# Causal linear-attention layer with a routed eight-expert gated MLP

A Trainium2 kernel in raw Bass, and a series of changes to it. Each change is traced through the code, then its result is given.

The kernel walks through 16 blocks of 256 rows for two batch entries, four tiles of 128 tokens a block. Each engine has its own instruction stream, and only semaphore counts, awaited through `reach` or a plain `wait_ge`, order the streams against each other. While PE, ACT and DVE run the eight experts of one block, the attention steps of the next block are threaded between them by the 28 slots of `STEPS`; block 0 uses `FIRST_STEPS`. Attention products share `att_ps` in two halves chosen by the parity of a step's number, and PE waits for the `READ_OUT` entry two numbers back before it rewrites a half. Operands of the projections and of the experts are split into a high part written by ACT and a low part written by DVE.

## The inputs

The reference program's inputs, by name, type and shape:

~~~text
L0_attn_hidden_states: float32 [2, 4096, 256]
L0_attn_Wq: float32 [256, 256]
L0_attn_Wk: float32 [256, 256]
L0_attn_Wv: float32 [256, 256]
L0_attn_Wo: float32 [256, 256]
L0_attn_norm_w: float32 [32]
L0_ffn_Wg: float32 [8, 256, 256]
L0_ffn_Wu: float32 [8, 256, 256]
L0_ffn_Wd: float32 [8, 256, 256]
L0_ffn_Wr: float32 [256, 8]
L0_ffn_temperature: float32 [1]
~~~

## The kernel

This version passes the check below. Parts that the changes do not touch are left out, as marked.

~~~python
import math
from contextlib import ExitStack
import concourse.bass as bass
from concourse import mybir
B, S, HID = 2, 4096, 256
H, D = 8, 32
E, INNER = 8, 256
P = 128
KT = HID // P
HG = H * D // P
HPG = H // HG
MT = INNER // P
ROWS = 256
BLOCKS = S // ROWS
TILES = B * ROWS // P
TOK = TILES * P
VA = D + 1
C = 64
PAIR = 2 * VA
LN_EPS = 1e-5
RMS_EPS = 1e-5
DENOM_EPS = 1.0
CENTER = 1.0 / math.e
LOWER = 0.5 - math.log(4.0 / 3.0)
UPPER = 0.5
TINY = 1e-8
STEPS = [
    [("xt", 0), ("xt", 1)],
    [("kv", 0)],
    [("q", 0), ("q", 1)],
    [("kv", 1), ("kt", 0)],
    [("su", 0), ("s", 0)],
    [("keep_x1",)],
    [("kt", 1)],
    [("o", 0), ("su", 1)],
    [("norm_stats", 0), ("s", 1)],
    [],
    [("norm_apply", 0)],
    [("o", 1)],
    [("ot", 0)],
    [("norm_stats", 1)],
    [("wo", 0)],
    [("norm_apply", 1), ("ln2_stats", 0)],
    [("ot", 1), ("ln2_apply", 0)],
    [("wo", 1), ("ln2_add", 0), ("ln3_stats", 0)],
    [("ln2_stats", 1)],
    [("ln3_apply", 0)],
    [("ft", 0), ("ln2_apply", 1)],
    [("ln2_add", 1), ("ln3_stats", 1)],
    [],
    [("ln3_apply", 1)],
    [("ft", 1)],
    [],
    [("ft_out", 0), ("ft_out", 1)],
    [],
]
FIRST_STEPS = [
    [("xt", 0), ("xt", 1)],
    [("kv", 0), ("q", 0)],
    [("q", 1), ("kt", 0)],
    [("su", 0), ("s", 0)],
    [("kv", 1)],
    [("o", 0), ("kt", 1)],
    [("su", 1)],
    [("s", 1), ("norm_stats", 0)],
    [],
    [("o", 1), ("norm_apply", 0)],
    [("ot", 0), ("norm_stats", 1)],
    [("wo", 0)],
    [("norm_apply", 1), ("ln2_stats", 0)],
    [("ot", 1)],
    [("ln2_apply", 0)],
    [("wo", 1), ("ln2_add", 0), ("ln3_stats", 0)],
    [("ln2_stats", 1)],
    [("ln3_apply", 0), ("ln2_apply", 1)],
    [("ft", 0), ("ln2_add", 1), ("ln3_stats", 1)],
    [("ft_out", 0)],
    [("ln3_apply", 1)],
    [("ft", 1)],
    [("ft_out", 1)],
    [],
]
FIRST_WARM = {("kv", 0): 4, ("s", 0): 1, ("kv", 1): 2, ("s", 1): 3, ("o", 1): 4, ("ot", 0): 4, ("wo", 0): 5, ("ot", 1): 5,
              ("wo", 1): 4, ("ft", 0): 10, ("ft", 1): 14}
ROUTER = ("r",)
def psum_steps(steps):
    return [s for after in steps for s in after
            if s[0] in ("xt", "q", "kv", "kt", "s", "o", "su", "ot", "wo", "ft")] + [ROUTER]
PSUM_STEPS, FIRST_PSUM_STEPS = psum_steps(STEPS), psum_steps(FIRST_STEPS)
N_PSUM = len(PSUM_STEPS)
def build_program(nc, x, wq_t, wkv_t, wo_t, norm_w, wg, wu, wd, wr, temperature, out):
    f32, f32r = mybir.dt.float32, mybir.dt.float32r
    ALU, ACT, AX = mybir.AluOpType, mybir.ActivationFunctionType, mybir.AxisListType
    ctx = ExitStack()
    with ctx:
        def sb(name, shape, dt=f32):
            return ctx.enter_context(nc.sbuf_tensor(name, shape, dt))
        def sem(name):
            return ctx.enter_context(nc.semaphore(name))
        w_hi = sb("w_hi", [P, 3 * E, 2, 256], f32r)
        w_lo = sb("w_lo", [P, 3 * E, 2, 256], f32r)
        wq_hi, wq_lo = sb("wq_hi", [P, KT, HID], f32r), sb("wq_lo", [P, KT, HID], f32r)
        wkv_hi, wkv_lo = sb("wkv_hi", [P, KT, 2 * HID], f32r), sb("wkv_lo", [P, KT, 2 * HID], f32r)
        wo_hi, wo_lo = sb("wo_hi", [P, HG, HID], f32r), sb("wo_lo", [P, HG, HID], f32r)
        wr_raw = sb("wr_raw", [P, KT, E])
# ... lines 106 to 130 left out
        NSTAGE = 6
# ... lines 132 to 157 left out
        def bank(name):
            return ctx.enter_context(nc.psum_tensor(name, [P, 512], f32))
# ... lines 160 to 162 left out
        att_ps = ctx.enter_context(nc.psum_tensor("att_ps", [P, 4, 512], f32))
        def counter(name, per_block, before_first=0):
            return sem(name), per_block, before_first
# ... lines 166 to 224 left out
        def reach(eng, count, block, k):
            s, per_block, first = count
            base, offset = block
            value = offset * per_block + k + first
            if isinstance(base, int):
                if base * per_block + value > first:
                    eng.wait_ge(s, base * per_block + value)
            else:
                eng.wait_ge(s, base * per_block + value)
        READ_OUT = {ROUTER: (rz_copied, 1)}
# ... lines 235 to 238 left out
        for p in range(2):
# ... lines 240 to 246 left out
            READ_OUT["ft", p] = (ft_ready, p + 1)
        def psum_order(a):
            return FIRST_PSUM_STEPS if isinstance(a[0], int) and a[0] + a[1] == 0 else PSUM_STEPS
        def number_of(step, a):
            return psum_order(a).index(step)
        def att_half(step, a):
            n = number_of(step, a) % 2
            columns = {"q": 512, "kv": 512, "s": 512, "su": B * HG * PAIR, "o": B * HPG * VA}.get(step[0], 256)
            return att_ps[:, 2 * n, :] if step[0] == "q" else att_ps[:, 2 * n:2 * n + 2, 0:columns]
        def is_last(f):
            return isinstance(f[0], int) and sum(f) == BLOCKS - 1
        def down_banks(f):
            return [down_ps[:, :]] + ([att_ps[:, n, :] for n in range(4)] if is_last(f) else [])
        def down_bank(e, p, f):
            banks = down_banks(f)
            return banks[(2 * e + p) % len(banks)]
        def down_is_read(eng, d, f):
            if d < 2:
                reach(eng, down_copied, f, d + 1)
            else:
                reach(eng, down_read, f, d - 1)
        UNITS = 3 * E
        def unit_src(u):
            return (wg, wu, wd)[u % 3][u // 3, :, :].rearrange("(k p) n -> p k n", p=P)
        def stage(u):
            n = (u + 4) % NSTAGE
            return n, late[:, 512 * n:512 * n + 512].rearrange("p (k n) -> p k n", k=2)
        wq_raw = late[:, 0:512].rearrange("p (k n) -> p k n", k=KT)
        wkv_raw = late[:, 512:1536].rearrange("p (k n) -> p k n", k=KT)
        wo_raw = late[:, 1536:2048].rearrange("p (k n) -> p k n", k=HG)
        ATT_W = 3
        def rows_of(dram, b, row):
            return dram[b, bass.ds(row, ROWS), :].rearrange("(c p) n -> p c n", p=P)
        def halves(ap):
            return ap.rearrange("p (a n) -> p a n", a=2)
        def tiles_of(tensor, b):
            return tensor[:, b:TILES:B, :]
        def out_add(engine, eng, p, f):
            ts = slice(2 * p, 2 * p + 2)
            reach(eng, x1_copied, f, 1)
            reach(eng, fin_ready, f, p + 1)
            engine.tensor_tensor(x1_kept[:, ts, :], x1_kept[:, ts, :], fin[:, ts, :], ALU.add).then_inc(out_ready[0], 1)
        block_scope = ctx.enter_context(nc.Block())
        @block_scope.sync
        def _(sp):
            def load_x(row):
                for b in range(B):
                    sp.dma_start(tiles_of(xs, b), rows_of(x, b, row)).then_inc(x_loaded[0], 16)
            def store_out(block, row):
                for p in range(2):
                    reach(sp, out_ready, block, p + 1)
                    sp.dma_start(out[:, bass.ds(row + p * P, P), :].rearrange("b p n -> p b n"),
                                 x1_kept[:, 2 * p:2 * p + 2, :]).then_inc(out_stored[0], 16)
            sp.sem_inc(out_stored[0], out_stored[2])
            load_x(0)
            sp.dma_start(wq_raw, wq_t.rearrange("(k p) n -> p k n", p=P)).then_inc(att_w_loaded[0], 16)
            sp.dma_start(wkv_raw, wkv_t.rearrange("(k p) n -> p k n", p=P)).then_inc(att_w_loaded[1], 16)
            sp.dma_start(nw[:, :], norm_w).then_inc(small_loaded, 16)
            sp.dma_start(wr_raw[:, :, :], wr.rearrange("(k p) n -> p k n", p=P)).then_inc(small_loaded, 16)
            sp.dma_start(temp[:, :], temperature.partition_broadcast(P)).then_inc(small_loaded, 16)
            sp.dma_start(wo_raw, wo_t.rearrange("(k p) n -> p k n", p=P)).then_inc(att_w_loaded[2], 16)
            for u in range(UNITS):
                n, slot = stage(u)
                if u >= 2:
                    sp.wait_ge(w_ready, {2: 1, 3: 2, 4: 2, 5: 3}.get(u, ATT_W + u - NSTAGE + 1))
                sp.dma_start(slot, unit_src(u)).then_inc(stage_loaded[n], 16)
            reach(sp, x1_ready, (0, 0), 2)
            load_x(ROWS)
            with sp.Fori(1, BLOCKS - 1) as i:
                reach(sp, x1_ready, (i, 0), 2)
                load_x(i * ROWS + ROWS)
                store_out((i, -1), i * ROWS - ROWS)
            store_out((BLOCKS - 2, 0), (BLOCKS - 2) * ROWS)
            store_out((BLOCKS - 1, 0), (BLOCKS - 1) * ROWS)
            reach(sp, out_stored, (BLOCKS, 0), 0)
        @block_scope.tensor
        def _(pe):
            def products(dst, pairs, before_low=None):
                terms = [(lhs, r_hi) for lhs_parts, (r_hi, _) in pairs for lhs in lhs_parts]
                low_terms = [(l_hi, r_lo) for (l_hi, _), (_, r_lo) in pairs]
                for n, (lhs, rhs) in enumerate(terms + low_terms):
                    if n == len(terms) and before_low:
                        before_low()
                    last = nc.tensor.matmul(dst, lhs, rhs, start=n == 0, stop=n == len(terms + low_terms) - 1)
                return last
            def att_step(step, a):
                if step not in PSUM_STEPS:
                    return
                kind, dst, number = step[0], att_half(step, a), number_of(step, a)
                if number >= 2:
                    count, k = READ_OUT[psum_order(a)[number - 2]]
                    reach(pe, count, a, k)
                else:
                    count, k = READ_OUT[PSUM_STEPS[N_PSUM - 2 + (number + N_PSUM) % 2]]
                    reach(pe, count, (a[0], a[1] - 1), k)
                if kind == "xt":
                    k = step[1]
                    for t in range(TILES):
                        if psum_order(a) is FIRST_PSUM_STEPS:
                            reach(pe, xn_ready, a, t + 1)
                        elif t == 0:
                            reach(pe, xn_ready, a, TILES)
                        last = nc.tensor.transpose(dst[:, t // 2, t % 2 * P:t % 2 * P + P], rows[:, t, k * P:k * P + P],
                                                   ident[:, :])
                elif kind == "q":
                    g = step[1]
                    reach(pe, xt_ready, a, KT)
                    last = products(dst, [((wq_hi[:, k, g * P:g * P + P], wq_lo[:, k, g * P:g * P + P]),
                                           (xt_hi[:, k, :], xt_lo[:, k, :])) for k in range(KT)])
                elif kind == "kv":
                    p = step[1]
                    reach(pe, xt_ready, a, KT)
                    for b in range(B):
                        t = slice((2 * p + b) * P, (2 * p + b) * P + P)
                        last = products(dst[:, b, :], [((xt_hi[:, k, t], xt_lo[:, k, t]), (wkv_hi[:, k, :], wkv_lo[:, k, :]))
                                                       for k in range(KT)])
                elif kind == "kt":
                    p = step[1]
                    reach(pe, k_ready, a, p + 1)
                    for b in range(B):
# ... lines 367 to 384 left out
                elif kind == "o":
                    p = step[1]
                    reach(pe, prob_ready, a, p + 1)
                    reach(pe, v_ready, a, p + 1)
                    reach(pe, state_ready, a, p + 1)
                    for b in range(B):
                        for i in range(2):
                            for g in range(HG):
                                tok = (2 * p + b) * P + C * i
                                nc.tensor.matmul(dst[C * g:C * g + C, i, b * HPG * VA:(b + 1) * HPG * VA],
                                                 q_t[:, g, tok:tok + C],
                                                 state[:, b, 2 * p + i, :, g * PAIR:g * PAIR + PAIR],
                                                 start=b == 0, stop=False)
                    for b in range(B):
                        for j in range(HPG):
                            for g in range(HG):
                                for i in range(2):
                                    chunk, c = slice(C * i, C * i + C), b * HPG * VA + j * VA
                                    last = nc.tensor.matmul(dst[C * g:C * g + C, i, c:c + VA],
                                                            prob[chunk, j // 2, b, 2 * g + j % 2, :],
                                                            v_sb[chunk, 2 * p + b, g * HPG + j, :],
                                                            start=False, stop=b == B - 1 and j == HPG - 1)
                elif kind == "su":
                    p = step[1]
                    if psum_order(a)[number - 2][0] != "kv":
                        reach(pe, v_ready, a, p + 1)
                    pe.sem_inc(quarters_begun, 1)
                    for b in range(B):
                        for g in range(HG):
                            for x in range(2):
                                for i in range(2):
                                    chunk, c, out_c = slice(C * i, C * i + C), g * P + 64 * x, (b * HG + g) * PAIR
                                    h = g * HPG + 2 * x
                                    last = nc.tensor.matmul(dst[64 * x:64 * x + 64, i, out_c:out_c + PAIR],
                                                            k_sb[chunk, 2 * p + b, c:c + 64], v_sb[chunk, 2 * p + b, h:h + 2, :],
                                                            start=True, stop=True)
                elif kind == "ot":
                    p = step[1]
                    reach(pe, on_ready, a, p + 1)
                    for b in range(B):
                        by_group = dst[:, b, :].rearrange("p (g i c) -> p i g c", g=HG, i=2)
                        for i in range(2):
                            last = nc.tensor.transpose(by_group[:, i, :, :], o_n[:, p, b, i * HPG:i * HPG + HPG, :], ident[:, :])
                elif kind == "wo":
                    p = step[1]
                    reach(pe, ot_ready, a, p + 1)
                    for b in range(B):
                        last = products(dst[:, b, :],
                                        [((ot_hi[:, b, g * P:g * P + P], ot_lo[:, b, g * P:g * P + P]),
                                          (wo_hi[:, g, :], wo_lo[:, g, :])) for g in range(HG)])
                elif kind == "ft":
                    p = step[1]
                    reach(pe, x1n_ready, a, p + 1)
# ... lines 438 to 450 left out
                def into(dst, n):
                    return products(dst[:, :], [((w_hi[:, 3 * e + n, k, c], w_lo[:, 3 * e + n, k, c]),
                                                 (ft_hi[:, k, :], ft_lo[:, k, :])) for k in range(KT)],
                                    before_low=lambda: reach(pe, ft_ready, f, 2))
# ... lines 455 to 459 left out
            def down(e, p, f):
# ... lines 461 to 464 left out
                elif earlier == -len(down_banks(f)):
                    reach(pe, down_read, f, 0)
                else:
                    reach(pe, rz_copied, f, 1)
# ... lines 469 to 475 left out
            def attention(n, a):
                for step in STEPS[n]:
                    att_step(step, a)
            def first_expert(a, f):
                attention(0, a)
                for m in range(MT):
                    up(1, m, f)
                    if m > 0:
                        attention(2 * m, a)
                    down(0, m, f)
                    attention(2 * m + 1, a)
            def rest(a, f):
                for e in range(2, E):
                    for m in range(MT):
                        up(e, m, f)
                        attention(4 * e - 4 + 2 * m, a)
                        down(e - 1, m, f)
                        attention(4 * e - 3 + 2 * m, a)
                up(0, 0, a)
                att_step(ROUTER, a)
                down(E - 1, 0, f)
                up(0, 1, a)
                down(E - 1, 1, f)
            def warm(count):
                for _ in range(count):
                    nc.tensor.matmul(gate_ps[:, 0:P], ident[:, :], ident[:, :], start=True, stop=True)
            pe.wait_ge(const_ready, 1)
            warm(14)
            for n, steps in enumerate(FIRST_STEPS):
                for step in steps:
                    warm(FIRST_WARM.get(step, 0))
                    if step == ("kv", 0):
                        pe.wait_ge(w_ready, 2)
                    if step == ("wo", 0):
                        pe.wait_ge(w_ready, ATT_W)
                    att_step(step, (0, 0))
            warm(2)
            pe.wait_ge(w_ready, ATT_W + 3)
            up(0, 0, (0, 0))
            pe.wait_ge(wr_ready, 1)
            att_step(ROUTER, (0, 0))
            up(0, 1, (0, 0))
            pe.wait_ge(w_ready, ATT_W + UNITS)
            first_expert((1, 0), (0, 0))
            with nc.Fori(1, BLOCKS - 1, engines=bass.OrderedEngineSet([nc.tensor.engine]), hint_back_edge=True) as i:
# ... lines 521 to 535 left out
        def _(act):
            def copy(dst, src):
                return nc.scalar.activation(dst, src, ACT.Copy)
            def ln_apply(n, k, a, dst, src, tiles, shift, rstd):
                reach(act, rstd_ready[n - 1], a, k)
                for t in tiles:
                    last = nc.scalar.activation(dst[:, t, :], src[:, t, :], ACT.Identity, bias=shift[:, t:t + 1],
                                                scale=rstd[:, t:t + 1])
                return last
            def normalise_x(a):
                for t in range(TILES):
                    ln_apply(1, 1, a, rows, xs, [t], shift1, rstd1).then_inc(xn_ready[0], 1)
            def normalise_out(p, f):
                ln_apply(4, p + 1, f, fin, fin, range(2 * p, 2 * p + 2), shift4, rstd4).then_inc(fin_ready[0], 1)
            def att_step(step, a):
                kind = step[0]
                if step in PSUM_STEPS and kind not in ("s", "su", "ft"):
                    reach(act, att_done, a, number_of(step, a) + 1)
                    src = att_half(step, a)
                if kind == "xt":
                    copy(halves(xt_hi[:, step[1], :]), src).then_inc(xt_hi_ready[0], 1)
                elif kind == "q":
                    copy(q_t[:, step[1], :], src).then_inc(q_ready[0], 1)
                elif kind == "kv":
                    ts = slice(2 * step[1], 2 * step[1] + 2)
                    copy(k_sb[:, ts, :], src[:, :, 0:HID]).then_inc(k_ready[0], 1)
                    copy(v_sb[:, ts, :, 0:D], src[:, :, HID:2 * HID].rearrange("p b (h d) -> p b h d", h=H))\
                        .then_inc(v_ready[0], 1)
                elif kind == "kt":
                    for j in range(2):
                        last = nc.scalar.activation(kz[:, :, j, :], src, ACT.Copy, scale=odd_even[:, j:j + 1])
                    last.then_inc(kz_ready[0], 1)
                elif kind == "o":
                    p = step[1]
                    reach(act, on_ready, a, p - 1)
                    for i in range(2):
                        last = copy(o_sb[p][:, :, i * HPG:i * HPG + HPG, :],
                                    src[:, i, :].rearrange("p (b j v) -> p b j v", b=B, j=HPG))
                    last.then_inc(o_copied[0], 1)
                    reach(act, rms_in_ready, a, p)
                    reach(act, o_copied, a, p + 1)
                    nc.scalar.activation(o_sq[:, :, :, :], o_sb[p], ACT.Square).then_inc(o_squared[0], 1)
                elif kind == "ot":
                    copy(ot_hi, src).then_inc(ot_hi_ready[0], 1)
                elif kind == "wo":
                    p = step[1]
                    copy(rows[:, 2 * p:2 * p + 2, :], src)\
                        .then_inc(wo_copied[0], 1)
                elif kind == "ft_out":
                    p = step[1]
                    reach(act, att_done, a, number_of(("ft", p), a) + 1)
                    reach(act, up_done, a, 0)
                    copy(ft_hi[:, :, p * 2 * P:(p + 1) * 2 * P], att_half(("ft", p), a))\
                        .then_inc(ft_hi_ready[0], 1)
                elif kind == "ln2_apply":
                    p = step[1]
                    ln_apply(2, p + 1, a, rows, rows, range(2 * p, 2 * p + 2), shift2, rstd2).then_inc(ln2_applied[0], 1)
                elif kind == "ln3_apply":
                    p = step[1]
                    ln_apply(3, p + 1, a, rows, x1, range(2 * p, 2 * p + 2), shift3, rstd3).then_inc(x1n_ready[0], 1)
                elif kind == "r":
                    reach(act, logit_ready, a, 0)
                    copy(rz[:, :, :, :], src[:, 0, 0:TILES * 2 * E].rearrange("p (t a e) -> p t a e", t=TILES, a=2))\
                        .then_inc(rz_copied[0], 1)
            def router_tanh(a):
                reach(act, logit_ready, a, 1)
                reach(act, dist_ready, a, 0)
                nc.scalar.activation(tanh[:, :, :], logit[:, :, :], ACT.Tanh, scale=half_inv_t[:, 0:1])\
                    .then_inc(tanh_ready[0], 1)
            def keep_x1(f):
                reach(act, x1_ready, f, 2)
                reach(act, out_stored, f, 0)
                copy(x1_kept[:, :, :], x1[:, :, :]).then_inc(x1_copied[0], 1)
            def silu(e, m, f):
                reach(act, gate_done, f, 2 * e + m + 1)
                reach(act, h_lo_ready, f, 2 * e + m - 1)
                nc.scalar.activation(h_f[:, m, :], gate_ps[:, :], ACT.Silu).then_inc(silu_ready[0], 1)
            def copy_down(p, f):
                reach(act, down_read, f, 0)
                reach(act, down_done, f, p + 1)
                copy(acc[:, 2 * p:2 * p + 2, :], halves(down_bank(0, p, f))).then_inc(down_copied[0], 1)
            def high(e, m, f):
                reach(act, h_ready, f, 2 * e + m + 1)
                reach(act, down_done, f, 2 * e - 2)
                copy(h_hi[:, e % 2, m, :], h_f[:, m, :]).then_inc(h_hi_ready[0], 1)
            def attention(n, a, f=None):
                for step in STEPS[n]:
                    if step[0] == "keep_x1":
                        if f is not None:
                            keep_x1(f)
                    else:
                        att_step(step, a)
            def high_of_unit(u):
                n, raw = stage(u)
                act.wait_ge(stage_loaded[n], 16 * ((u // NSTAGE) + 1))
                copy(w_hi[:, u, :, :], raw).then_inc(w_hi_ready, 1)
            def first_expert(a, f, done):
                if a is not None:
                    attention(0, a, f)
                silu(1, 0, f)
                high(1, 0, f)
                copy_down(0, f)
                if a is not None:
                    attention(1, a, f)
                silu(1, 1, f)
                high(1, 1, f)
                if a is not None:
                    attention(2, a, f)
                if done is not None:
                    normalise_out(0, done)
                copy_down(1, f)
                if a is not None:
                    attention(3, a, f)
                if done is not None:
                    normalise_out(1, done)
            def rest(a, f, more=True):
                for e in range(2, E):
                    for m in range(MT):
                        silu(e, m, f)
                        attention(4 * e - 4 + 2 * m, a, f)
                        high(e, m, f)
                        attention(4 * e - 3 + 2 * m, a, f)
                silu(0, 0, a)
                att_step(ROUTER, a)
                high(0, 0, a)
                if more:
                    normalise_x((a[0], a[1] + 1))
                silu(0, 1, a)
                router_tanh(a)
                high(0, 1, a)
            act.wait_ge(att_w_loaded[0], 16)
            copy(wq_hi[:, :, :], wq_raw).then_inc(w_hi_ready, 1)
            normalise_x((0, 0))
            act.wait_ge(att_w_loaded[1], 16)
            copy(wkv_hi[:, :, :], wkv_raw).then_inc(w_hi_ready, 1)
            for step in FIRST_STEPS[0]:
                att_step(step, (0, 0))
            act.wait_ge(wo_scaled, 1)
            copy(wo_hi[:, :, :], wo_raw).then_inc(w_hi_ready, 1)
            act.wait_ge(small_loaded, 48)
            copy(wr_hl[:, :, 0:E], wr_raw[:, :, :])
            copy(wr_h0[:, :, 0:E], wr_raw[:, :, :])
            nc.scalar.activation(wr_h0[:, :, E:2 * E], wr_raw[:, :, :], ACT.Copy, scale=0.0).then_inc(wr_hi_ready, 1)
            for n, steps in enumerate(FIRST_STEPS):
                if n > 0:
                    for step in steps:
                        att_step(step, (0, 0))
                high_of_unit(n)
            act.wait_ge(temp_ready, 1)
            act.wait_ge(w_ready, ATT_W + UNITS - 2)
            silu(0, 0, (0, 0))
            att_step(ROUTER, (0, 0))
            high(0, 0, (0, 0))
            router_tanh((0, 0))
            normalise_x((1, 0))
            silu(0, 1, (0, 0))
            high(0, 1, (0, 0))
            first_expert((1, 0), (0, 0), None)
            with act.Fori(1, BLOCKS - 1) as i:
                rest((i, 0), (i, -1))
                first_expert((i, 1), (i, 0), (i, -1))
            rest((BLOCKS - 1, 0), (BLOCKS - 2, 0), more=False)
            f = (BLOCKS - 1, 0)
            first_expert(None, f, None)
            for e in range(2, E):
                for m in range(MT):
                    silu(e, m, f)
                    high(e, m, f)
                if e in (3, 4):
                    normalise_out(e - 3, (BLOCKS - 2, 0))
                if e == 6:
                    keep_x1(f)
            normalise_out(0, f)
            normalise_out(1, f)
        @block_scope.vector
        def _(dve):
            def settle(ins):
                ins.then_inc(dve_own, 1)
                dve.wait_ge(dve_own, 1).then_inc(dve_own, -1)
            def low(dst, src, high_part):
                return nc.vector.tensor_tensor(dst, src, high_part.bitcast(f32), ALU.subtract)
            def ln_stats(n, src, tiles, bn, mv):
# ... lines 718 to 723 left out
            def x_stats(a):
                reach(dve, x_loaded, a, 32)
                ln_stats(1, xs, range(TILES), bn1, mv1)
            def att_step(step, a):
                kind = step[0]
                if kind == "xt":
                    k = step[1]
                    reach(dve, xt_hi_ready, a, k + 1)
                    low(halves(xt_lo[:, k, :]), att_half(step, a), halves(xt_hi[:, k, :])).then_inc(xt_ready[0], 1)
                elif kind == "s":
                    reach(dve, att_done, a, number_of(step, a) + 1)
                    each = [P, 2, 4 * HG, C]
                    nc.vector.tensor_tensor(prob[:, :, :, :, :].rearrange("p r b n c -> p r (b n) c"),
                                            att_half(step, a).rearrange("p r (n c) -> p r n c", c=C),
                                            causal[:, :, :].unsqueeze(1).broadcast_to(each), ALU.mult)\
                        .then_inc(prob_ready[0], 1)
                elif kind == "su":
                    n = 2 * step[1]
                    reach(dve, att_done, a, number_of(step, a) + 1)
# ... lines 743 to 752 left out
                    last.then_inc(state_ready[0], 1)
                elif kind == "norm_stats":
                    p = step[1]
                    reach(dve, o_squared, a, p + 1)
                    nc.vector.tensor_scalar(den2[:, :, :], o_sq[:, :, :, D], DENOM_EPS ** 2, RMS_EPS, ALU.max, ALU.mult)
                    settle(nc.vector.tensor_reduce(ssq[:, :, :], o_sq[:, :, :, 0:D], AX.X, ALU.add))
                    nc.vector.scalar_tensor_tensor(rms_in[:, :, :], ssq[:, :, :], 1.0 / D, den2[:, :, :], ALU.mult, ALU.add)\
                        .then_inc(rms_in_ready[0], 1)
                elif kind == "norm_apply":
                    p = step[1]
                    reach(dve, rms_ready, a, p + 1)
                    nc.vector.tensor_tensor(o_n[:, p, :, :, :], o_sb[p][:, :, :, 0:D],
                                            rms_f[:, p, :, :].unsqueeze(3).broadcast_to([P, B, H, D]), ALU.mult)\
                        .then_inc(on_ready[0], 1)
                elif kind == "ot":
                    p = step[1]
                    reach(dve, ot_hi_ready, a, p + 1)
                    low(ot_lo, att_half(step, a), ot_hi).then_inc(ot_ready[0], 1)
                elif kind == "ln2_stats":
                    p = step[1]
                    reach(dve, wo_copied, a, p + 1)
                    ln_stats(2, rows, range(2 * p, 2 * p + 2), bn2, mv2)
                elif kind == "ln2_add":
                    p = step[1]
                    ts = slice(2 * p, 2 * p + 2)
                    reach(dve, ln2_applied, a, p + 1)
                    reach(dve, x1_copied, a, 0)
                    nc.vector.tensor_tensor(x1[:, ts, :], rows[:, ts, :], xs[:, ts, :], ALU.add).then_inc(x1_ready[0], 1)
                elif kind == "ln3_stats":
                    p = step[1]
                    reach(dve, x1_ready, a, p + 1)
                    ln_stats(3, x1, range(2 * p, 2 * p + 2), bn3, mv3)
                elif kind == "ft_out":
                    p = step[1]
                    c = slice(p * 2 * P, (p + 1) * 2 * P)
                    reach(dve, ft_hi_ready, a, p + 1)
                    low(ft_lo[:, :, c], att_half(("ft", p), a), ft_hi[:, :, c])\
                        .then_inc(ft_ready[0], 1)
            def hidden(e, m, f):
                reach(dve, silu_ready, f, 2 * e + m + 1)
                reach(dve, up_done, f, 2 * e + m + 1)
                nc.vector.tensor_tensor(h_f[:, m, :], h_f[:, m, :], up_ps[m][:, :], ALU.mult).then_inc(h_ready[0], 1)
            def low_hidden(e, m, f):
                reach(dve, h_hi_ready, f, 2 * e + m + 1)
                low(h_lo[:, e % 2, m, :], h_f[:, m, :], h_hi[:, e % 2, m, :]).then_inc(h_lo_ready[0], 1)
            def scale_first(p, f):
                reach(dve, route_ready, f, 1)
                reach(dve, down_copied, f, p + 1)
                for t in range(2 * p, 2 * p + 2):
                    last = nc.vector.tensor_scalar(acc[:, t, :], acc[:, t, :], route[:, t, 0:1], None, ALU.mult)
                last.then_inc(acc_scaled[0], 1)
            def add_down(e, p, f):
                if e == 1:
                    reach(dve, acc_scaled, f, p + 1)
                if e == E - 1 and is_last(f):
                    reach(dve, down_read, f, 2 * (e - 2) + p + 1)
                reach(dve, down_done, f, 2 * e + p + 1)
                for n in range(2):
                    t, src = 2 * p + n, down_bank(e, p, f)[:, n * HID:(n + 1) * HID]
                    dst = fin if e == E - 1 else acc
                    last = nc.vector.scalar_tensor_tensor(dst[:, t, :], src, route[:, t, e:e + 1], acc[:, t, :],
                                                          ALU.mult, ALU.add)
                last.then_inc(down_read[0], 1)
            def out_stats(p, f):
                reach(dve, down_read, f, 2 * (E - 2) + p + 1)
                ln_stats(4, fin, range(2 * p, 2 * p + 2), bn4, mv4)
            def route_rank(a):
                shape = [P, TILES, E, E]
                mine, other = (dist[:, :, :].unsqueeze(n).broadcast_to(shape) for n in (3, 2))
                reach(dve, dist_ready, a, 1)
                nc.vector.tensor_tensor(nearer[:, :, :, :], other, mine, ALU.is_lt)
                settle(nc.vector.tensor_tensor(as_near[:, :, :, :], other, mine, ALU.is_equal))
                settle(nc.vector.tensor_tensor(as_near[:, :, :, :], as_near[:, :, :, :],
                                               before[:, :, :, :].broadcast_to(shape), ALU.mult))
# ... lines 827 to 838 left out
                nc.vector.tensor_scalar(chosen[:, 1, :], sums[:, 0, :], TINY, None, ALU.is_lt)
                settle(nc.vector.tensor_scalar(guarded[:, :, :], sums[:, :, :], TINY, None, ALU.max))
                settle(nc.vector.reciprocal(guarded[:, :, :], guarded[:, :, :]))
                settle(nc.vector.tensor_tensor(guarded[:, :, :], guarded[:, :, :], chosen[:, :, :], ALU.mult))
                settle(nc.vector.tensor_tensor(kinds[:, :, :, :], kinds[:, :, :, :],
                                               guarded[:, :, :].unsqueeze(3).broadcast_to(per_expert), ALU.mult))
                nc.vector.tensor_tensor(route[:, :, :], kinds[:, 0, :, :], kinds[:, 1, :, :], ALU.add)\
                    .then_inc(route_ready[0], 1)
            def attention(n, a):
                for step in STEPS[n]:
                    att_step(step, a)
            LAG = 2
            def low_of_unit(u):
                dve.wait_ge(w_hi_ready, ATT_W + u + 1)
                low(w_lo[:, u, :, :], stage(u)[1], w_hi[:, u, :, :]).then_inc(w_ready, 1)
            x_stats((0, 0))
            nc.vector.memset(state[:, :, :, :, :], 0.0)
            settle(nc.vector.memset(v_sb[:, :, :, D:VA], 1.0))
            dve.wait_ge(w_hi_ready, 1)
            low(wq_lo[:, :, :], wq_raw, wq_hi[:, :, :]).then_inc(w_ready, 1)
            dve.wait_ge(w_hi_ready, 2)
            low(wkv_lo[:, :, :], wkv_raw, wkv_hi[:, :, :]).then_inc(w_ready, 1)
            dve.wait_ge(small_loaded, 48)
            dve.wait_ge(att_w_loaded[2], 16)
            for g in range(HG):
                last = nc.vector.tensor_scalar(wo_raw[:, g, :], wo_raw[:, g, :], nw[:, g:g + 1], None, ALU.mult)
            last.then_inc(wo_scaled, 1)
            for step in FIRST_STEPS[0]:
                att_step(step, (0, 0))
            dve.wait_ge(w_hi_ready, 3)
            low(wo_lo[:, :, :], wo_raw, wo_hi[:, :, :]).then_inc(w_ready, 1)
            dve.wait_ge(wr_hi_ready, 1)
            low(wr_hl[:, :, E:2 * E], wr_raw[:, :, :], wr_hl[:, :, 0:E]).then_inc(wr_ready, 1)
            settle(nc.vector.reciprocal(half_inv_t[:, :], temp[:, :]))
            nc.vector.tensor_scalar(half_inv_t[:, :], half_inv_t[:, :], 0.5, None, ALU.mult).then_inc(temp_ready, 1)
            dve.wait_ge(const_ready, 1)
            def first_expert(a, f, done):
                if a is not None:
                    attention(0, a)
                hidden(1, 0, f)
                low_hidden(1, 0, f)
                if done is not None:
                    out_stats(0, done)
                    out_stats(1, done)
                route_rank(f)
                if a is not None:
                    attention(1, a)
                hidden(1, 1, f)
                low_hidden(1, 1, f)
                if a is not None:
                    attention(2, a)
                route_weights(f)
                if a is not None:
                    attention(3, a)
                scale_first(0, f)
                scale_first(1, f)
                if a is not None and done is not None:
                    reach(dve, out_ready, done, 2)
            def rest(a, f, more=True):
                for e in range(2, E):
                    for m in range(MT):
                        hidden(e, m, f)
                        attention(4 * e - 4 + 2 * m, a)
                        add_down(e - 1, m, f)
                        low_hidden(e, m, f)
                        attention(4 * e - 3 + 2 * m, a)
                if more:
                    x_stats((a[0], a[1] + 1))
                for m in range(MT):
                    hidden(0, m, a)
                    low_hidden(0, m, a)
                    add_down(E - 1, m, f)
            for n, steps in enumerate(FIRST_STEPS):
                if n > 0:
                    for step in steps:
                        att_step(step, (0, 0))
                if n >= LAG:
                    low_of_unit(n - LAG)
            for u in range(len(FIRST_STEPS) - LAG, UNITS):
                low_of_unit(u)
            x_stats((1, 0))
            for m in range(MT):
                hidden(0, m, (0, 0))
                low_hidden(0, m, (0, 0))
            first_expert((1, 0), (0, 0), None)
            with dve.Fori(1, BLOCKS - 1) as i:
                rest((i, 0), (i, -1))
                first_expert((i, 1), (i, 0), (i, -1))
            rest((BLOCKS - 1, 0), (BLOCKS - 2, 0), more=False)
            f = (BLOCKS - 1, 0)
            first_expert(None, f, (BLOCKS - 2, 0))
            for e in range(2, E):
                for m in range(MT):
# ... lines 932 to 944 left out
        def _(pool):
            def settle(ins):
                ins.then_inc(pool_own, 1)
                pool.wait_ge(pool_own, 1).then_inc(pool_own, -1)
# ... lines 949 to 955 left out
            def x_root(a):
                inverse_root(1, 1, slice(0, TILES), a, mv1, var1, rstd1, shift1)
            def out_root(f):
                for p in range(2):
                    inverse_root(4, p + 1, slice(2 * p, 2 * p + 2), f, mv4, var4, rstd4, shift4)
            def att_step(step, a):
                kind = step[0]
                if kind == "ln2_stats":
                    p = step[1]
                    inverse_root(2, p + 1, slice(2 * p, 2 * p + 2), a, mv2, var2, rstd2, shift2)
                elif kind == "ln3_stats":
                    p = step[1]
                    inverse_root(3, p + 1, slice(2 * p, 2 * p + 2), a, mv3, var3, rstd3, shift3)
                elif kind == "norm_stats":
                    p = step[1]
                    reach(pool, rms_in_ready, a, p + 1)
                    nc.gpsimd.tensor_tensor(rms_f[:, p, :, :], rms_in[:, :, :], minus_half[:, :, :], ALU.pow)\
                        .then_inc(rms_ready[0], 1)
            def router_logit(a):
                reach(pool, rz_copied, a, 1)
                nc.gpsimd.tensor_tensor(logit[:, :, :], rz[:, :, 0, :], rz[:, :, 1, :], ALU.add).then_inc(logit_ready[0], 1)
# ... lines 977 to 992 left out
            def attention(n, a):
                for step in STEPS[n]:
                    att_step(step, a)
# ... lines 996 to 1043 left out
def kernel(L0_attn_hidden_states, L0_attn_Wq, L0_attn_Wk, L0_attn_Wv, L0_attn_Wo, L0_attn_norm_w,
# ... lines 1045 to 1049 left out
    layouts = {
# ... lines 1051 to 1054 left out
        "norm_w": np.tile(L0_attn_norm_w, H).reshape(HG, P).T,
# ... lines 1056 to 1063 left out
    for name, a in layouts.items():
        a = np.ascontiguousarray(a)
        arrays[f"in_{name}"] = a
        args.append(nc.dram_tensor(f"in_{name}", a.shape, _mybir.dt.from_np(a.dtype), kind="ExternalInput").ap())
    args.append(nc.dram_tensor("out_rows", (B, S, HID), _mybir.dt.float32, kind="ExternalOutput").ap())
# ... lines 1069 to 1072 left out
~~~

## The check

Each version is built for the chip and then run in the instruction-level simulator with its race detector on. The run must end, and the outputs must be finite and agree with the reference within bounds. A version can fail by a data race (a PSUM bank conflict among them), a semaphore race, a deadlock, NaN or inf, wrong values, a read of memory that it has not written, or a refusal by the build. The simulator fills memory that was never written with NaN and refuses most reads of bytes that still belong to an earlier tile.

## Change 1, to the kernel above

~~~diff
--- before.py
+++ after.py
@@ -26,32 +26,32 @@
 TINY = 1e-8
 STEPS = [
     [("xt", 0), ("xt", 1)],
-    [("kv", 0)],
-    [("q", 0), ("q", 1)],
-    [("kv", 1), ("kt", 0)],
-    [("su", 0), ("s", 0)],
+    [],
+    [("kv", 0), ("q", 0)],
+    [],
+    [("q", 1), ("kv", 1)],
     [("keep_x1",)],
-    [("kt", 1)],
+    [("kt", 0), ("su", 0)],
+    [],
+    [("s", 0), ("kt", 1)],
+    [],
     [("o", 0), ("su", 1)],
+    [],
     [("norm_stats", 0), ("s", 1)],
-    [],
     [("norm_apply", 0)],
-    [("o", 1)],
-    [("ot", 0)],
+    [("o", 1), ("ot", 0)],
     [("norm_stats", 1)],
     [("wo", 0)],
     [("norm_apply", 1), ("ln2_stats", 0)],
-    [("ot", 1), ("ln2_apply", 0)],
+    [("ot", 1)],
+    [("ln2_apply", 0)],
     [("wo", 1), ("ln2_add", 0), ("ln3_stats", 0)],
     [("ln2_stats", 1)],
-    [("ln3_apply", 0)],
-    [("ft", 0), ("ln2_apply", 1)],
+    [("ln3_apply", 0), ("ln2_apply", 1)],
     [("ln2_add", 1), ("ln3_stats", 1)],
-    [],
+    [("ft", 0)],
     [("ln3_apply", 1)],
-    [("ft", 1)],
-    [],
-    [("ft_out", 0), ("ft_out", 1)],
+    [("ft", 1), ("ft_out", 0), ("ft_out", 1)],
     [],
 ]
 FIRST_STEPS = [
~~~

The change spreads the entries of STEPS differently over the 28 slots, putting o 1 with ot 0, delaying ft 0, and placing ft 1 in the same slot as both ft_out steps. Two things are to be checked: whether PSUM_STEPS still pairs each att_half with the right READ_OUT wait, and whether the waits in the ft 1 and ft_out slot are all met by work queued earlier.

Read through `psum_steps`, the new list gives kv 0, q 0, q 1, kv 1, kt 0, su 0, s 0, kt 1 after xt 1, then o 0, su 1, s 1, o 1, ot 0 and on to ft 1 and `ROUTER`: the same 21 entries in the same order. `number_of`, and the parity that `att_half` takes from it, keep their values. Step 19, ft 1, uses half 1 and waits for the `READ_OUT` entry of step 17, wo 1.

Slot 26 follows `up(7, 1, f)` on PE. There ft 1 asks for `x1n_ready` 2, raised by ACT's ln3_apply 1 in slot 25 from the statistics of slot 23. ACT's ft_out steps wait for `att_done` 19 and 20, from ft 0 in slot 24 and ft 1 in front of them. They also wait for `reach(act, up_done, a, 0)`, whose last product is `up(7, 1, f)`, already ahead in PE's stream. DVE waits for `ft_hi_ready` from those copies. Each wait points to an earlier slot or step.

Verdict: it passes the check.

Result: the version passed the check.

## Change 2, to the kernel above

~~~diff
--- before.py
+++ after.py
@@ -804,8 +804,6 @@
             def add_down(e, p, f):
                 if e == 1:
                     reach(dve, acc_scaled, f, p + 1)
-                if e == E - 1 and is_last(f):
-                    reach(dve, down_read, f, 2 * (e - 2) + p + 1)
                 reach(dve, down_done, f, 2 * e + p + 1)
                 for n in range(2):
                     t, src = 2 * p + n, down_bank(e, p, f)[:, n * HID:(n + 1) * HID]
@@ -854,17 +852,15 @@
             x_stats((0, 0))
             nc.vector.memset(state[:, :, :, :, :], 0.0)
             settle(nc.vector.memset(v_sb[:, :, :, D:VA], 1.0))
-            dve.wait_ge(w_hi_ready, 1)
-            low(wq_lo[:, :, :], wq_raw, wq_hi[:, :, :]).then_inc(w_ready, 1)
-            dve.wait_ge(w_hi_ready, 2)
-            low(wkv_lo[:, :, :], wkv_raw, wkv_hi[:, :, :]).then_inc(w_ready, 1)
             dve.wait_ge(small_loaded, 48)
             dve.wait_ge(att_w_loaded[2], 16)
             for g in range(HG):
                 last = nc.vector.tensor_scalar(wo_raw[:, g, :], wo_raw[:, g, :], nw[:, g:g + 1], None, ALU.mult)
             last.then_inc(wo_scaled, 1)
-            for step in FIRST_STEPS[0]:
-                att_step(step, (0, 0))
+            dve.wait_ge(w_hi_ready, 1)
+            low(wq_lo[:, :, :], wq_raw, wq_hi[:, :, :]).then_inc(w_ready, 1)
+            dve.wait_ge(w_hi_ready, 2)
+            low(wkv_lo[:, :, :], wkv_raw, wkv_hi[:, :, :]).then_inc(w_ready, 1)
             dve.wait_ge(w_hi_ready, 3)
             low(wo_lo[:, :, :], wo_raw, wo_hi[:, :, :]).then_inc(w_ready, 1)
             dve.wait_ge(wr_hi_ready, 1)
~~~

The change drops the last-block down_read wait from add_down, moves the wo_raw scaling ahead of wq_lo and wkv_lo, and deletes the loop over FIRST_STEPS[0] from DVE's preamble. Two things are to be checked: whether acc is complete before add_down(E - 1, p) reads it, and whether DVE writes xt_lo and raises xt_ready for the first block.

In block 15 `add_down(7, p)` now awaits only `down_done` 15 + p, while `add_down(6, p)` marks its `acc` write with `down_read` 11 + p. Five rotating banks separate the two counts, so this read has lost its ordering at p = 0. It lies in the last of 16 blocks.

DVE's xt branch ends in `.then_inc(xt_ready[0], 1)`. `FIRST_STEPS[0]` holds xt 0 and xt 1; the deleted loop ran them, and the later loop over `FIRST_STEPS` still has `if n > 0`. For block 0 `xt_lo` is unwritten and `xt_ready` stays 0. PE transposes xt 0 and xt 1, so `att_done` is 2. At kv 0, step 2, it needs xt 0 read out, which DVE's `low` finishes, and then `reach(pe, xt_ready, a, KT)`, count 2. PE stops. ACT's kv branch waits for `att_done` 3. DVE runs on to su 0, step 6, and waits for `att_done` 7. Only PE raises that count, and DVE's next xt step belongs to block 1, behind su 0. The circle closes in block 0, long before block 15.

Verdict: it deadlocks.

Result: the version deadlocked.

~~~text
DeadlockException: Deadlock detected!
simulate(): machine quiescent with 25 timeline(s) still parked — deadlock:
  core 0 I-202: parked on SemWait { wait: SyncWait { sync_type: semaphore, id: 105, ant_name: Some("xt_ready"), wait_mode: sem_ge_imm, wait_value: Some(1), wait_reg: None }, receive_overhead_ns: 12 }
  core 0 I-2850: parked on SemWait { wait: SyncWait { sync_type: semaphore, id: 102, ant_name: Some("att_done"), wait_mode: sem_ge_imm, wait_value: Some(3), wait_reg: None }, receive_overhead_ns: 8 }
  core 0 I-2851: parked on DeviceAcquire { device: Engine { engine: Activation, component: WAIT_STAGE }, role: OTHER, parts: DeviceParts { mask: 65535, mode: 0 } }
  core 0 I-2853: parked on DeviceAcquire { device: Engine { engine: Activation, component: WAIT_STAGE }, role: OTHER, parts: DeviceParts { mask: 65535, mode: 0 } }
[cut]
~~~

## Change 3, to the kernel above

~~~diff
--- before.py
+++ after.py
@@ -342,10 +342,8 @@
                 if kind == "xt":
                     k = step[1]
                     for t in range(TILES):
-                        if psum_order(a) is FIRST_PSUM_STEPS:
+                        if t == TILES - 1 or psum_order(a) is FIRST_PSUM_STEPS:
                             reach(pe, xn_ready, a, t + 1)
-                        elif t == 0:
-                            reach(pe, xn_ready, a, TILES)
                         last = nc.tensor.transpose(dst[:, t // 2, t % 2 * P:t % 2 * P + P], rows[:, t, k * P:k * P + P],
                                                    ident[:, :])
                 elif kind == "q":
~~~

The change moves the wait of later blocks for all TILES counts of xn_ready from before the first transpose of an xt step to before the last. Two things are to be checked: whether the first block still waits for t + 1 before each transpose, and whether in later blocks every tile of rows is written by normalise_x before PE transposes it.

`psum_order` returns the list object itself, and for (0, 0) that is `FIRST_PSUM_STEPS`. The new condition is then true at every t, and PE asks for `xn_ready` 1, 2, 3 and 4 before its four transposes. The first block is ordered.

In later blocks the condition is true only at t = 3. For block 1, tiles 0, 1 and 2 of `rows` in xt 0 stand behind `pe.wait_ge(w_ready, ATT_W + UNITS)` and step 0's wait for `rz_copied` 1. ACT raises `rz_copied` in `att_step(ROUTER, (0, 0))` and calls `normalise_x((1, 0))` after it. DVE's last `low_of_unit` completes `w_ready`, and `x_stats((1, 0))`, whose statistics `normalise_x` needs, follows it. PE can therefore transpose tile 0 while `rows` still holds block 0's ln3_apply output. ACT's write waits in `ln_apply` for `rstd_ready`, not for PE. Read and write of `rows` have no order between them: a data race, with three tiles open to old data.

Verdict: it fails with a data race.

Result: the version failed with a data race.

~~~text
RaceCondition: Single-core race (core 0)
WRITE(rows) without proper synchronization with prior op READ(rows) which is PE instruction #381, but this WRITE is only synchronized with PE instructions through #368.
Prior Instruction I-615 :  PE Matmult wait:S[rz_copied]>=1 out=[dt.float32@att_ps_set:[[2048, 128], [1, 128]]] in=[dt.float32@ident_set:[[128, 128], [1, 128]], dt.float32@rows_set:[[1024, 128], [1, 128]]] start_tensor_calc=True stop_tensor_calc=True is_transpose=True tile_size=(128, 128) tile_position=(0, 0) 
Current Instruction I-2957 : ACT Activation wait:S[rstd1_ready]>=2 out=[dt.float32@rows_set:[[1024, 128], [1, 256]]] in=[dt.float32@xs_set:[[1024, 128], [1, 256]], dt.float32@shift1_set:[[4, 128], [1, 1]], dt.float32@rstd1_set:[[4, 128], [1, 1]], 0] func=ActivationFunctionType.Identity  update:S[xn_ready]++1
~~~

## Change 4, to the kernel above

~~~diff
--- before.py
+++ after.py
@@ -665,11 +665,9 @@
                 high(0, 1, a)
             act.wait_ge(att_w_loaded[0], 16)
             copy(wq_hi[:, :, :], wq_raw).then_inc(w_hi_ready, 1)
-            normalise_x((0, 0))
             act.wait_ge(att_w_loaded[1], 16)
             copy(wkv_hi[:, :, :], wkv_raw).then_inc(w_hi_ready, 1)
-            for step in FIRST_STEPS[0]:
-                att_step(step, (0, 0))
+            normalise_x((0, 0))
             act.wait_ge(wo_scaled, 1)
             copy(wo_hi[:, :, :], wo_raw).then_inc(w_hi_ready, 1)
             act.wait_ge(small_loaded, 48)
@@ -677,9 +675,8 @@
             copy(wr_h0[:, :, 0:E], wr_raw[:, :, :])
             nc.scalar.activation(wr_h0[:, :, E:2 * E], wr_raw[:, :, :], ACT.Copy, scale=0.0).then_inc(wr_hi_ready, 1)
             for n, steps in enumerate(FIRST_STEPS):
-                if n > 0:
-                    for step in steps:
-                        att_step(step, (0, 0))
+                for step in steps:
+                    att_step(step, (0, 0))
                 high_of_unit(n)
             act.wait_ge(temp_ready, 1)
             act.wait_ge(w_ready, ATT_W + UNITS - 2)
@@ -696,7 +693,8 @@
                 first_expert((i, 1), (i, 0), (i, -1))
             rest((BLOCKS - 1, 0), (BLOCKS - 2, 0), more=False)
             f = (BLOCKS - 1, 0)
-            first_expert(None, f, None)
+            first_expert(None, f, (BLOCKS - 2, 0))
+            keep_x1(f)
             for e in range(2, E):
                 for m in range(MT):
                     silu(e, m, f)
~~~

The change runs ACT's first normalise_x and xt steps later in the preamble, and adds the BLOCKS - 2 normalise_out calls and a keep_x1 call before the last expert loop. Two things are to be checked: whether ACT and DVE cannot block each other over wo_scaled and xt_hi_ready, and whether normalise_out and keep_x1 run exactly as often as fin_ready and x1_copied are counted.

DVE raises `wo_scaled` before its loop over `FIRST_STEPS[0]`, where `reach(dve, xt_hi_ready, a, k + 1)` stands. Ahead of `wo_scaled` it needs loads and `w_hi_ready` 1 and 2, which are ACT's first two copies. ACT waits for `wo_scaled` and runs its xt steps afterwards, at n = 0, so `xt_hi_ready` follows and no circle forms.

Each `normalise_out` raises `fin_ready` once, and a block owes two. Blocks 0 to 13 give 28. `first_expert(None, f, (BLOCKS - 2, 0))` adds two for block 14, and `normalise_out(e - 3, (BLOCKS - 2, 0))` at e 3 and 4 adds two again: 32. `out_add` for half 0 of block 15 waits for the first count past the 30 of blocks 0 to 14, which a duplicate has supplied. The true `normalise_out(0, f)`, the 33rd, writes `fin` in place after all eight experts. `out_add` can read `fin` without that write being finished, a data race. `keep_x1(f)` also runs twice, taking `x1_copied` to 17 for 16 blocks; its second copy repeats the same `x1`, and `fin` is what breaks.

Verdict: it fails with a data race.

Result: the version failed with a data race.

~~~text
RaceCondition: Single-core race (core 0)
READ(shared) without proper synchronization with prior op WRITE(shared) which is Activation instruction #1264, but this READ is only synchronized with Activation instructions through #1263.
Prior Instruction I-3526 : ACT Activation wait:S[rstd4_ready]>=31 out=[dt.float32@shared_set:[[1024, 128], [1, 256]]] in=[dt.float32@shared_set:[[1024, 128], [1, 256]], dt.float32@shift4_set:[[4, 128], [1, 1]], dt.float32@rstd4_set:[[4, 128], [1, 1]], 0] func=ActivationFunctionType.Identity 
Current Instruction I-4474 : DVE TensorTensor wait:S[fin_ready]>=31 out=[dt.float32@late_set+2048:[[3072, 128], [1, 512]]] in=[dt.float32@late_set+2048:[[3072, 128], [1, 512]], dt.float32@shared_set:[[1024, 128], [1, 512]]] op=AluOpType.add  update:S[out_ready]++1
  Fil
~~~

## Change 5, on top of change 1

~~~diff
--- before.py
+++ after.py
@@ -31,27 +31,27 @@
     [],
     [("q", 1), ("kv", 1)],
     [("keep_x1",)],
-    [("kt", 0), ("su", 0)],
+    [("kt", 0), ("kt", 1)],
     [],
-    [("s", 0), ("kt", 1)],
+    [("su", 0), ("su", 1)],
     [],
-    [("o", 0), ("su", 1)],
+    [("s", 0), ("s", 1)],
     [],
-    [("norm_stats", 0), ("s", 1)],
+    [("o", 0), ("norm_stats", 0), ("o", 1)],
+    [],
+    [("norm_stats", 1)],
     [("norm_apply", 0)],
-    [("o", 1), ("ot", 0)],
-    [("norm_stats", 1)],
-    [("wo", 0)],
-    [("norm_apply", 1), ("ln2_stats", 0)],
-    [("ot", 1)],
-    [("ln2_apply", 0)],
-    [("wo", 1), ("ln2_add", 0), ("ln3_stats", 0)],
-    [("ln2_stats", 1)],
-    [("ln3_apply", 0), ("ln2_apply", 1)],
-    [("ln2_add", 1), ("ln3_stats", 1)],
-    [("ft", 0)],
+    [("ot", 0)],
+    [("norm_apply", 1), ("carry",)],
+    [("wo", 0), ("ot", 1)],
+    [("ln2_stats", 0)],
+    [("wo", 1), ("ln2_apply", 0)],
+    [("ln2_add", 0), ("ln3_stats", 0), ("ln2_stats", 1)],
+    [("ln2_apply", 1)],
+    [("ln2_add", 1), ("ln3_stats", 1), ("ln3_apply", 0)],
+    [],
     [("ln3_apply", 1)],
-    [("ft", 1), ("ft_out", 0), ("ft_out", 1)],
+    [("ft", 0), ("ft", 1), ("ft_out", 0), ("ft_out", 1)],
     [],
 ]
 FIRST_STEPS = [
@@ -67,7 +67,7 @@
     [("o", 1), ("norm_apply", 0)],
     [("ot", 0), ("norm_stats", 1)],
     [("wo", 0)],
-    [("norm_apply", 1), ("ln2_stats", 0)],
+    [("norm_apply", 1), ("carry",), ("ln2_stats", 0)],
     [("ot", 1)],
     [("ln2_apply", 0)],
     [("wo", 1), ("ln2_add", 0), ("ln3_stats", 0)],
~~~

The change groups the two halves of kt, su, s and o in STEPS, shifts the later steps, and adds a carry entry to both step lists. Two things are to be checked: whether kz holds each half's keys until that half's s step has read them, and whether prob holds the result of s 0 until o 0 has read it.

`kz` has no index by half: ACT's kt branch writes `kz[:, :, j, :]` for j 0 and 1 whichever p it serves. In the new list kt 0 is step 6, kt 1 step 7 and s 0 step 10. ACT's kt 1 waits for `att_done` 8, which covers PE's steps up to kt 1's own transposes. In the version it starts from, s 0 was step 8 and kt 1 step 9, so `att_done` 10 covered the products of s 0, which consume `kz`. Now s 0's count is 11, and 8 neither covers it nor shows that kt 0's two writes are finished. kt 1 writes over kt 0's unsynchronized writes, a data race on `kz`, and the keys of half 0 are replaced before s 0 runs.

`prob` is also written whole by every s step. s 1 is step 11 and waits for `att_done` 12, while o 0 is step 12, count 13. DVE may replace half 0's result before o 0 reads it. That second fault lies in slot 10; the two kt steps share slot 6 and come first.

Verdict: it fails with a data race.

Result: the version failed with a data race.

~~~text
RaceCondition: Single-core race (core 0)
WRITE(kz) without proper synchronization with prior op WRITE(kz) which is Activation instruction #95, but this WRITE is only synchronized with Activation instructions through #91.
Prior Instruction I-3040 : ACT Activation wait:S[att_done]>=R[Activation_tmp_3037] out=[dt.float32@kz_set:[[1024, 128], [512, 2], [1, 256]]] in=[dt.float32@att_ps_set:[[2048, 128], [512, 2], [1, 256]], 0, dt.float32@odd_even_set:[[2, 128], [1, 1]], 0] func=ActivationFunctionType.Copy 
Current Instruction I-3045 : ACT Activation wait:S[att_done]>=R[Activation_tmp_3042] out=[dt.float32@kz_set:[[1024, 128], [512, 2], [1, 256]]] in=[dt.float32@att_ps_set+1024:[[2048, 128], [512, 2], [1, 256]], 0, dt.float32@odd_even_set:[[2, 128], [1, 1]], 0] func=ActivationFunctionType.Copy 
~~~

## Change 6, to the kernel above

~~~diff
--- before.py
+++ after.py
@@ -406,8 +406,7 @@
                                                             start=False, stop=b == B - 1 and j == HPG - 1)
                 elif kind == "su":
                     p = step[1]
-                    if psum_order(a)[number - 2][0] != "kv":
-                        reach(pe, v_ready, a, p + 1)
+                    reach(pe, v_ready, a, p + 1)
                     pe.sem_inc(quarters_begun, 1)
                     for b in range(B):
                         for g in range(HG):
~~~

The change makes the su step on PE wait for v_ready at p + 1 always, where before it skipped the wait if the PSUM step two places earlier was kv. Two things are to be checked: whether ACT can always raise v_ready that far without needing the waiting su step, and whether delaying the increment of quarters_begun leaves no engine waiting in a cycle.

`FIRST_PSUM_STEPS` has su 0 at 6 behind q 1 at 4, and su 1 at 11 behind o 0 at 9; `PSUM_STEPS` has su 1 at 11 behind kt 1 at 9. In those three cases the old test already let the wait run. The one new wait is su 0 of later blocks, step 7, where entry 5 is kv 1. It asks for `v_ready` 1, raised by ACT's copy into `v_sb` for kv 0. That copy needs `att_done` 3, the products of step 2, which PE issues five steps before su 0. ACT runs it in slot 1, and su 0 stands in slot 4.

`pe.sem_inc(quarters_begun, 1)` follows the wait. At the head of su 0 PE already waits for the `READ_OUT` entry of kv 1, and ACT's kv 1 copies stand behind the `v_sb` copy of kv 0 in ACT's FIFO queue. The increment thus already depended on ACT having passed kv 0. The new wait adds no engine and no later step to that chain, so it closes no cycle.

Verdict: it passes the check.

Result: the version passed the check.
